# A change to a kernel

A Trainium2 kernel in raw Bass. Each change is traced through the code before it is run; then its result is given, and at the end why.

## The inputs

The reference program's inputs, by name, type and shape:

~~~text
L0_attn_x: float32 [16, 512, 128]
L0_attn_Wq: float32 [128, 128]
L0_attn_bq: float32 [128]
L0_attn_Wk: float32 [128, 128]
L0_attn_bk: float32 [128]
L0_attn_Wv: float32 [128, 128]
L0_attn_bv: float32 [128]
L0_attn_Wo: float32 [128, 128]
L0_attn_bo: float32 [128]
L0_ffn_shared_up: float32 [2, 64, 128]
L0_ffn_shared_down: float32 [2, 128, 64]
L0_ffn_routed_up: float32 [16, 64, 128]
L0_ffn_routed_down: float32 [16, 128, 64]
L0_ffn_router_w: float32 [16, 128]
L1_attn_qw: float16 [128, 128]
L1_attn_kw: float16 [128, 128]
L1_attn_vw: float16 [128, 128]
L1_attn_ow: float16 [128, 128]
L1_ffn_router_w: float32 [128, 8]
L1_ffn_router_b: float32 [8]
L1_ffn_w1: float32 [8, 128, 1024]
L1_ffn_w2: float32 [8, 512, 128]
~~~

## The kernel

This version passes the check below. Parts that the changes do not touch are left out, as marked.

~~~python
from contextlib import ExitStack
import numpy as np
import concourse.bass as bass
from concourse import mybir
ALU = mybir.AluOpType
ACT = mybir.ActivationFunctionType
F32 = mybir.dt.float32
F16 = mybir.dt.float16
BF16 = mybir.dt.bfloat16
I32 = mybir.dt.int32
U32 = mybir.dt.uint32
AX_X = mybir.AxisListType.X
P = 128
B, L, D = 16, 512, 128
NT = L // P
# ... lines 16 to 20 left out
NC = 1 + NR0 * ED // P
KVW = 2 * D + 1 + NR0
E1, F1 = 8, 512
FC = F1 // P
CAP = B * L + P
NTILE = B * NT + E1
RING = 4
SL = 5
U = 6
NTAB = NTILE + U
EPS = 1e-5
EPS_Z = 1e-4
BIG = 256.0
# ... lines 34 to 39 left out
def constants():
    f = np.float32
    t = np.zeros((P, int(KO[-1])), f)
# ... lines 43 to 46 left out
    row = i[:, None] % 64 + 64 * np.arange(2)[None, :]
    upper = np.where(i[None, None, :] > row[:, :, None], -1e10, 0.0)
    lower = np.where(i[None, None, :] < row[:, :, None], -1e10, 0.0)
# ... lines 50 to 65 left out
    put(K_E, np.concatenate([np.arange(E1) * CAP, E1 - np.arange(E1), np.arange(E1 + 1)])[None, :].astype(f))
# ... lines 67 to 72 left out
SLOTS = [[(0, 0, 0, 0), (1, 1, 0, 0)], [(0, 2, 0, 0), (1, 3, 0, 0)],
# ... lines 74 to 78 left out
VALUES = {1: (0, 1), 3: (2, 3), 4: (4,)}
def valued(n):
    return 3 * (n // SL) + (1, 1, 2, 2, 3)[n % SL]
BEGIN = {"gated": 1}
# ... lines 83 to 86 left out
FIRST = placed(
    stats0=[-57.35],
# ... lines 89 to 97 left out
    gT=[-40.05],
    at0T=[-39.05])
SECOND = placed(
    down=[-34.9, -33.5, -33.2, -30.9, -30.85, -30.2, -29.3, -28.65, -27.8],
    gated=[-36.55, -35, -34.1, -33.5, -33.05, -32.45, -29.9, -28.6],
    x1=[-27.4],
    stats1=[-26.25],
    norm1=[-25.65],
    xnT1=[-25.1],
    rope=[-24.3, -23.3],
    parts=[-23.55, -22.35],
    relay=[-20],
    v=[-19.2],
    logits=[-23.65],
    route1=[-20.45],
    expert=[-19.65],
    ranks=[-17.05],
    sort=[-18.25, -17.5, -14.95, -13.45])
ATTENTION = placed(
    score=[0, 0.1, 1.45, 3.05, 7.4, 8.2, 9.25, 10.3, 12.35, 13.05, 13.85, 14.05, 14.6, 14.7, 15.2, 15.35, 15.75,
           16.1, 16.95, 19.25],
    max=[-7.8, -7.8, -7.75, -3.6, -2.85, -2.05, 0.4, 0.75, 1.2, 1.35, 3.45, 4.1, 4.85, 4.9, 5.25, 5.9, 7.1, 8.3, 9.3,
         10.35],
    mparts=[-2.85, 3.3, 8.15, 10.35],
    mrows=[-0.85, 5.2, 10.4, 12.1],
    value=[1.45, 7.5, 9.7, 12.65, 13.95, 14.35, 14.95, 15.65, 17, 19.2, 20.15, 20.2],
# ... lines 124 to 135 stand in the diff
    return TILE0 + STEP * n
LAST += [(tile(n) + 0.05, "load", n + U) for n in range(NTILE - U)]
LAST += [(tile(n - 1) - 0.5, "staged", n) for n in range(NTILE)] + [(tile(n - 1) + 0.3, "rows", n) for n in range(NTILE)]
LAST += [(tile(n - 1) - 0.15, "turned", n) for n in range(NTILE)] + [(tile(n), "hidden", n) for n in range(NTILE)]
LAST += [(tile(n + 1) + 0.15, "outputs", n) for n in range(NTILE)]
# ... lines 141 to 150 stand in the diff
    "gT": ("gT", 1), "at0T": ("at0T", 1), "x1": ("x1", 1), "xnT1": ("xl", 1), "logits": ("logits", 1),
    "rope": ("rope", 2), "v": ("vst", 1), "heads": ("heads", 2), "ranks": ("base", 1), "mrows": ("mrow", G), "mT": ("mT", 1), "out": ("x2", 1),
}
TWO = ("attn0", "rope")
def banks(order):
    turns, free, held = [5, 6, 7], [None] * 8, None
    work, snext = {}, 0
    def take():
        at = turns.pop(0)
        if at == held:
            turns.append(at)
            at = turns.pop(0)
        turns.append(at)
        return at
    for stage in order:
        name, b, i = stage
        if name in ("max", "score"):
            work[stage] = [(snext, free[snext])]
            free[snext] = ("max", b * G * NU + i + 1) if name == "max" else ("exp", b * NS + i + 1)
            free[snext + 1] = free[snext]
            snext = (snext + 2) % 4
        if name == "sums":
            free[4] = "oT", 2 * b + i + 1
        if name == "down" and i == 0:
            held = take()
            work[stage] = [(held, free[held])]
        if name == "down" and i == NC - 1:
            free[held], held = ("yT", b + 1), None
        if name in FREED:
            sem, per = FREED[name]
            work[stage] = []
            for _ in range(2 if name in TWO else 1):
                at = take()
                work[stage].append((at, free[at]))
                free[at] = sem, b * per + i + 1
        if name == "turned":
            if i == 0:
                turns = [7]
            at = take() if i < NBETWEEN else 2
            work[stage] = [(at, free[at])]
            free[at] = "xsT", i + 1
        if name == "hidden":
            at = 5 if i < NBETWEEN or i % 2 else 0
            work[stage] = [(at, free[at])]
            free[at] = free[at + 1] = "glu", i + 1
        if name == "outputs":
            at = take() if i < NBETWEEN else 3 + i % 2
            work[stage] = [(at, free[at])]
            free[at] = "ycopy", i + 1
    return work
def once(names):
    return names.split()
SEMS = once(
    "xnT0_mm kvr_mm up_mm q_mm kv_mm attn0_mm gT_mm at0T_mm downs y_mm xnT1_mm logits_mm qk_mm v_mm ranks_mm "
    "m_mm max_mm score_mm pv oT_mm mT_mm out_mm xsT_mm h_mm yo_mm "
# ... lines 206 to 212 stand in the diff
    pass
def place(nc, ctx, io):
    m = Memory()
    def sb(name, shape, dt=F32, where=ctx):
        return where.enter_context(nc.sbuf_tensor(name, shape, dt))
    m.X = sb("X", [P, B * NT, D])
    m.kc = sb("kc", [P, int(KO[-1])])
    m.base = sb("base", [P, E1])
    m.token = sb("token", [P, NT])
    m.zeros = sb("zeros", [P, D + 2])
    m.qp = [sb(f"qp{i}", [P, HP, L], F16) for i in range(2)]
    m.kp = [sb(f"kp{i}", [P, HP, L], F16) for i in range(2)]
    flow = sb("flow", [P, 2 * NT * H * VW + RING * 2 * L])
    m.vst = [flow[:, i * NT * H * VW:(i + 1) * NT * H * VW].rearrange("p (t h c) -> p t h c", t=NT, h=H) for i in range(2)]
    m.pt = flow[:, 2 * NT * H * VW:].rearrange("p (r c) -> p r c", r=RING)
    m.wo1 = sb("wo1", [P, D])
# ... lines 229 to 237 stand in the diff
    m.mT = sb("mT", [P, L])
    early = sb("early", [P, NC * L + (NC - 1) * L])
    m.hid = early[:, 0:NC * L].rearrange("p (c l) -> p c l", c=NC)
    m.share = early[:, NC * L:]
    m.w1 = early[:, 0:E1 * 2 * F1]
    m.kvr = m.share[:, 0:NT * KVW].rearrange("p (t c) -> p t c", t=NT)
    m.ks = m.share[:, NT * KVW:NT * KVW + 2 * L].rearrange("p (t s d) -> p t s d", t=NT, s=2)
    m.qs = m.share[:, NT * KVW + 2 * L:NT * KVW + 4 * L].rearrange("p (s l) -> p s l", s=2)
    m.gates = m.share.rearrange("p (c l) -> p c l", c=NC - 1)
    with ExitStack() as side:
        m.wq = sb("wq", [P, D], where=side)
        m.wkv = sb("wkv", [P, KVW], where=side)
        m.bkv = sb("bkv", [P, KVW], where=side)
        m.wo = sb("wo", [P, D], where=side)
        m.up = sb("up", [P, NC * P], where=side)
        m.down = sb("down", [P, NC, D], where=side)
        m.cols = sb("cols", [P, 2], where=side)
        m.qk16 = sb("qk16", [P, 4 * D], F16, side)
        m.v16 = sb("v16", [P, D], F16, side)
        m.o16 = sb("o16", [P, D], F16, side)
        m.rw1 = sb("rw1", [P, E1], where=side)
        m.rb1 = sb("rb1", [P, E1], where=side)
        m.trib = sb("trib", [P, P], BF16, side)
        m.oneb = sb("oneb", [P, P], BF16, side)
        m.neghalf = sb("neghalf", [P, NT], where=side)
        m.st = sb("st", [P, 2, NT, 6], where=side)
# ... lines 264 to 266 left out
        m.xn = [sb(f"xn{n}", [P, NT, D + 2 * n], where=side) for n in range(2)]
        m.xnT = [sb(f"xnT{n}", [P, L], where=side) for n in range(2)]
        m.ra = sb("ra", [P, L], where=side)
        m.qT = sb("qT", [P, L], where=side)
        m.kvm = sb("kvm", [P, 2, D + H], where=side)
        m.den = sb("den", [P, NT, H], where=side)
        m.rden = sb("rden", [P, NT, H], where=side)
        m.parts = sb("parts", [P, 2, L], F16, side)
        m.at0 = sb("at0", [P, NT, H, HD], where=side)
        m.at0T = sb("at0T", [P, L], where=side)
        m.sm = sb("sm", [P, 3, NT], where=side)
        m.e0 = sb("e0", [P, NT, NR0], where=side)
        m.px = sb("px", [P, NT, NR0 + NSENT], where=side)
        m.top = sb("top", [P, NT, 8], where=side)
        m.rest = sb("rest", [P, NT, NR0 + NSENT], where=side)
        m.gate = sb("gate", [P, NT, NR0], where=side)
        m.yT = sb("yT", [P, L], where=side)
        m.gT = m.yT[0:NR0, :]
        m.xh, m.xl = m.parts[:, 0, :], m.parts[:, 1, :]
        m.rb = sb("rb", [P, L], where=side)
        m.qkh = sb("qkh", [P, 2, L], F16, side)
        m.qkl = sb("qkl", [P, 2, L], F16, side)
        m.lg1 = sb("lg1", [P, NT, E1], where=side)
        m.s1 = sb("s1", [P, 5, NT], where=side)
        m.e1 = sb("e1", [P, NT, E1], where=side)
        m.p1 = sb("p1", [P, NT, E1], where=side)
# ... lines 293 to 299 stand in the diff
    m.rowu = sb("rowu", [P, U], U32)
    m.jr = sb("jr", [P, 4, NTAB])
    m.ji = sb("ji", [P, 3, NTAB], I32)
    m.xsb = sb("xsb", [P, U, D + 2])
    m.x2g = sb("x2g", [P, U, D])
    m.xsT = sb("xsT", [P, 2, P])
    m.w1s = sb("w1s", [P, WS, 2 * F1])
    both = m.w1s[:, :, :].rearrange("p w f -> p (w f)")[:, 0:2 * (E1 + 1) * NTAB].rearrange("p (k e j) -> p k e j", k=2, j=NTAB)
    m.ja, m.jb = both[:, 0], both[:, 1]
    m.tanh = sb("tanh", [P, 2, F1])
    m.act1 = sb("act1", [P, 2, F1])
    m.ysb = sb("ysb", [P, U, D])
    m.PS = ctx.enter_context(nc.psum_tensor("PS", [P, 8, L], F32))
# ... lines 313 to 321 stand in the diff
    return m
def const(m, i):
    return m.kc[:, int(KO[i]):int(KO[i + 1])]
WS = 3
NW, NWUP, NWREST = 3, 3, 9
LATE = 2
NOROW = 2 * B * L
def tensor_program(nc, m, s, order, work):
    pe = nc.tensor
    ident = const(m, K_ID)
    def bank(stage, n=0):
        i, freed = work[stage][n]
        if freed:
            pe.wait_ge(s[freed[0]], freed[1])
        return m.PS[:, i, :]
    def turn(ps, src, done):
        for t in range(NT):
            ins = pe.transpose(ps[:, t * P:(t + 1) * P], src(t), ident)
        ins.then_inc(s[done], 1)
    def xnT0(b, i):
        if b == 0:
            pe.wait_ge(s["d_w"], 16 * NW)
        pe.wait_ge(s["norm0"], b + 1)
        turn(bank(("xnT0", b, i)), lambda t: m.xn[0][:, t, :], "xnT0_mm")
    def kvr(b, t):
        if t == 0:
            pe.wait_ge(s["xnT0"], b + 1)
        ps = bank(("kvr", b, t))
# ... lines 350 to 355 left out
        ps = bank(("up", b, c))
# ... lines 357 to 361 left out
        ps = bank(("q", b, i))
# ... lines 363 to 365 left out
        ps = bank(("kv", b, i))
# ... lines 367 to 371 left out
    def attn0(b, i):
        pe.wait_ge(s["kv"], b + 1)
        pe.wait_ge(s["qs"], b + 1)
        got = [bank(("attn0", b, i), n) for n in range(2)]
        for t in range(NT):
            for sc in range(2):
                ins = pe.matmul(got[t // 2][:, t % 2 * 256:t % 2 * 256 + D + H], m.qs[:, sc, t * P:(t + 1) * P],
                                m.kvm[:, sc, :], start=(sc == 0), stop=(sc == 1))
        ins.then_inc(s["attn0_mm"], 1)
    def gT(b, i):
        pe.wait_ge(s["gate"], b + 1)
        ps = bank(("gT", b, i))
# ... lines 384 to 389 left out
    def down(b, c):
# ... lines 391 to 396 left out
        else:
            pe.wait_ge(s["gated"], b * (NC - 1) + c)
# ... lines 399 to 401 left out
    def x1(b, i):
        pe.wait_ge(s["yT"], b + 1)
        turn(bank(("x1", b, i)), lambda t: m.yT[:, t * P:(t + 1) * P], "y_mm")
    def xnT1(b, i):
        pe.wait_ge(s["norm1"], b + 1)
        turn(bank(("xnT1", b, i)), lambda t: m.xn[1][:, t, 0:D], "xnT1_mm")
    def logits(b, i):
        pe.wait_ge(s["xh"], b + 1)
        ps = bank(("logits", b, i))
# ... lines 411 to 413 left out
    def rope(b, n):
        pe.wait_ge(s["xl"], b + 1)
        for sw in range(2):
            ps = bank(("rope", b, n), sw)
# ... lines 418 to 420 left out
    def v(b, i):
        ps = bank(("v", b, i))
# ... lines 423 to 426 left out
        ins.then_inc(s["v_mm"], 1)
    def ranks(b, i):
# ... lines 429 to 431 left out
        ps = bank(("ranks", b, i))
# ... lines 433 to 438 left out
        ins.then_inc(s["ranks_mm"], 1)
    def score_banks(stage):
        i, freed = work[stage][0]
# ... lines 442 to 445 left out
        at = 64 * (h % 2)
        return tensor[b % 2][at:at + MROW + 2, h // 2, columns]
    def masks(ps, places, side, done):
        for half in range(2):
            for k in range(2):
                first, last = places[k][0] // P, places[k][-1] // P
                o = ps[:, k, :].rearrange("p (a c) -> p a c", c=P)[:, first:last + 1:max(last - first, 1), 64 * half:64 * half + 64]
                rows = slice(64 * k, 64 * k + 64)
                ins = pe.matmul(o, m.negb[rows, side, half, :],
                                m.eyeb[rows, :].unsqueeze(1).to_broadcast([64, len(places[k]), 64]),
                                start=False, stop=(half == 1), skip_group_check=True)
        ins.then_inc(s[done], 1)
    def maxima(b, i):
# ... lines 459 to 465 left out
        ps = score_banks(("max", b, i))
# ... lines 467 to 470 left out
        masks(ps, [[o + qt * P for bank, _, qt, o in MAXIMA[n] if bank == k] for k in range(2)], 1, "max_mm")
    def mrows(b, g):
        pe.wait_ge(s["mparts"], b * G + g + 1)
        ps = bank(("mrows", b, g)).bitcast(F16)
        for t in range(NT):
            ins = pe.transpose(ps[:, t * P:(t + 1) * P], m.mt[:, g % 2, t, :], m.identh[:, :])
        ins.then_inc(s["m_mm"], 1)
    def scores(b, u):
# ... lines 479 to 481 left out
        ps = score_banks(("score", b, u))
# ... lines 483 to 487 left out
    def value(b, u):
        g = u // SL
        pe.wait_ge(s["kept"], b * NS + u + 1)
# ... lines 491 to 495 left out
        parts = [(n, *part) for n in VALUES[u % SL] for part in SLOTS[n]]
        for n, k, j, kt, o in sorted(parts, key=lambda part: part[3]):
# ... lines 498 to 510 left out
        ps = bank(("out", b, i))
# ... lines 512 to 514 left out
    def turned(_, n):
        pe.wait_ge(s[f"d_xs{n % U}"], 16 * (n // U + 1))
        ps = bank(("turned", 0, n))
        pe.transpose(ps[:, 0:P], m.xsb[:, n % U, 0:D], ident).then_inc(s["xsT_mm"], 1)
    def hidden(_, n):
# ... lines 520 to 522 left out
        at = work[("hidden", 0, n)][0][0]
# ... lines 524 to 527 left out
    def outputs(_, n):
# ... lines 529 to 532 left out
        ps = bank(("outputs", 0, n))
        for c in range(FC):
            ins = pe.matmul(ps[:, 0:D], m.act1[:, n % 2, c * P:(c + 1) * P], m.w2[:, bass.ds(off + c * D, D)],
                            start=(c == 0), stop=(c == FC - 1))
        ins.then_inc(s["yo_mm"], 1)
    share = dict(xnT0=xnT0, kvr=kvr, up=up, q=q, kv=kv, attn0=attn0, gT=gT, at0T=at0T, down=down, x1=x1, xnT1=xnT1,
                 logits=logits, rope=rope, v=v, ranks=ranks, max=maxima, mrows=mrows, score=scores, value=value,
                 heads=heads, mT=mT, out=out, turned=turned, hidden=hidden, outputs=outputs)
    for name, b, i in order:
        if name in share:
            share[name](b, i)
def scalar_program(nc, m, s, order, work):
    act = nc.scalar
    def wk(stage, n=0):
        return m.PS[:, work[stage][n][0], :]
# ... lines 548 to 555 left out
    def q(b, i):
        act.wait_ge(s["q_mm"], b + 1)
        if b:
            act.wait_ge(s["qs"], b)
# ... lines 560 to 563 left out
    def gT(b, i):
# ... lines 565 to 567 left out
        act.copy(m.gT, wk(("gT", b, i))[0:NR0, :]).then_inc(s["gT"], 1)
# ... lines 569 to 578 left out
        ps = wk(("xnT1", b, i))
        act.copy(m.xh, ps)
        act.copy(m.xnT[1][:, :], ps).then_inc(s["xh"], 1)
    def parts(b, n):
        act.wait_ge(s["rotated"], 2 * b + n + 1)
# ... lines 584 to 586 left out
    def v(b, i):
        act.wait_ge(s["v_mm"], b + 1)
        if b < 2:
            act.wait_ge(s["fills"], 4)
        else:
            act.wait_ge(s["pv"], 3 * G * (b - 1))
        for half in range(2):
            src = wk(("v", b, i)).rearrange("p (t h d) -> p t h d", d=32, t=NT)[:, :, half::2, :]
            to = m.vst[b % 2][:, :, :, 16 * half:16 * half + HD].rearrange("p t (g j) d -> p t g j d", j=4)
            ins = act.copy(to[:, :, half::2, :, :], src.rearrange("p t g (j d) -> p t g j d", d=HD))
# ... lines 597 to 602 left out
        ps = wk(("mrows", b, g)).bitcast(F16)
# ... lines 604 to 608 left out
    def scores(b, u):
# ... lines 610 to 613 left out
        i = work[("score", b, u)][0][0]
# ... lines 615 to 624 left out
    def staged(_, n):
        if n == 0:
            act.wait_ge(s["tables"], 1)
# ... lines 628 to 631 left out
        act.copy(m.w1s[:, n % WS, :], m.w1[:, bass.ds(off, 2 * F1)]).then_inc(s["staged"], 1)
    def turned(_, n):
# ... lines 634 to 637 left out
    def hidden(_, n):
# ... lines 639 to 642 left out
    def casts(_, i):
# ... lines 644 to 650 left out
    share = dict(casts=casts, xnT0=xnT0, up=up, q=q, route0=route0, gT=gT, at0T=at0T, down=down, xnT1=xnT1, parts=parts,
                 v=v, route1=route1, mrows=mrows, score=scores, sums=sums, mT=mT, staged=staged, turned=turned,
                 hidden=hidden)
    for name, b, i in order:
        if name in share:
            share[name](b, i)
def vector_program(nc, m, s, order, work):
    dve = nc.vector
    chain = [0]
    def wk(stage, n=0):
        return m.PS[:, work[stage][n][0], :]
    def alone():
        dve.sem_inc(s["junk"], 1)
    def then(ins):
        chain[0] += 1
        ins.then_inc(s["chain"], 1)
        dve.wait_ge(s["chain"], chain[0])
    def stats(n, b):
        xt = m.X[:, b * NT:(b + 1) * NT, :]
        alone()
# ... lines 671 to 673 left out
        alone()
# ... lines 675 to 677 left out
    def normalize(n, b):
        xt = m.X[:, b * NT:(b + 1) * NT, :]
        dve.wait_ge(s[f"rstd{n}"], b + 1)
        for t in range(NT):
            ins = dve.tensor_scalar(m.xn[n][:, t, 0:D], xt[:, t, :], m.mv[:, n, t, 0:1], m.rstd[:, n, t:t + 1],
                                    ALU.subtract, ALU.mult)
        ins.then_inc(s[f"norm{n}"], 1)
    def stats0(b, i):
# ... lines 686 to 696 left out
    def norm1(b, i):
        if b:
            dve.wait_ge(s["xnT1_mm"], b)
            dve.wait_ge(s["d_sorted"], 16 * NT * b)
        normalize(1, b)
    def kvr(b, t):
        dve.wait_ge(s["kvr_mm"], b * NT + t + 1)
        if t == 0 and b:
            dve.wait_ge(s["gated"], (NC - 1) * b)
        dve.tensor_tensor(m.kvr[:, t, :], wk(("kvr", b, t))[:, 0:KVW], m.bkv[:, :], ALU.add).then_inc(s["kvr"], 1)
        dve.wait_ge(s["kvr"], b * NT + t + 1)
        for sc in range(2):
            ins = dve.tensor_scalar(m.ks[:, t, sc, :], m.kvr[:, t, 0:D], 0.0,
                                    const(m, K_SC)[:, sc * NT + t:sc * NT + t + 1], ALU.max, ALU.mult)
        ins.then_inc(s["ks"], 1)
    def kv(b, i):
        dve.wait_ge(s["kv_mm"], b + 1)
        ps = wk(("kv", b, i))
        if b:
            dve.wait_ge(s["attn0_mm"], b)
        for sc in range(2):
            dve.tensor_tensor(m.kvm[:, sc, 0:D], ps[:, sc * 256:sc * 256 + D], const(m, K_BD), ALU.mult)
            ins = dve.tensor_scalar(m.kvm[:, sc, D:], const(m, K_BH), ps[:, sc * 256 + D:sc * 256 + D + 1], None, ALU.mult)
        ins.then_inc(s["kv"], 1)
    def shifted(src, width, ex, done):
        then(dve.tensor_reduce(m.sm[:, 0, :], src, AX_X, ALU.max))
        dve.tensor_tensor(ex, src, m.sm[:, 0, :].unsqueeze(2).to_broadcast([P, NT, width]),
                          ALU.subtract).then_inc(s[done], 1)
    def shares(ex, width, out):
        then(dve.tensor_reduce(m.sm[:, 1, :], ex, AX_X, ALU.add))
        then(dve.reciprocal(m.sm[:, 2, :], m.sm[:, 1, :]))
        return dve.tensor_tensor(out, ex, m.sm[:, 2, :].unsqueeze(2).to_broadcast([P, NT, width]), ALU.mult)
# ... lines 729 to 731 left out
    def gate(b, i):
        dve.wait_ge(s["e0"], b + 1)
        if b == 0:
            dve.wait_ge(s["fills"], 1)
        then(shares(m.e0[:, :, :], NR0, m.px[:, :, 0:NR0]))
        alone()
# ... lines 738 to 741 left out
        alone()
# ... lines 743 to 747 left out
        dve.tensor_tensor(m.gate[:, :, :], m.px[:, :, 0:NR0], m.rest[:, :, 0:NR0], ALU.subtract).then_inc(s["gate"], 1)
    def attn0(b, i):
# ... lines 750 to 758 left out
        for n in range(2):
            o = got[n].rearrange("p (t c) -> p t c", t=2)[:, :, 0:D].rearrange("p t (h d) -> p t h d", h=H)
            r = m.rden[:, 2 * n:2 * n + 2, :].unsqueeze(3).to_broadcast([P, 2, H, HD])
            ins = dve.tensor_tensor(m.at0[:, 2 * n:2 * n + 2, :, :], o, r, ALU.mult)
        ins.then_inc(s["at0"], 1)
    def x1(b, i):
        xt = m.X[:, b * NT:(b + 1) * NT, :]
        dve.wait_ge(s["y_mm"], b + 1)
        dve.tensor_tensor(xt, xt, wk(("x1", b, i)).rearrange("p (t d) -> p t d", t=NT), ALU.add).then_inc(s["x1"], 1)
    def stats1(b, i):
        dve.wait_ge(s["x1"], b + 1)
        stats(1, b)
    def xnT1(b, i):
        dve.wait_ge(s["xh"], b + 1)
        dve.tensor_tensor(m.xl, wk(("xnT1", b, i)), m.xh, ALU.subtract).then_inc(s["xl"], 1)
# ... lines 774 to 777 left out
    def rope(b, n):
# ... lines 779 to 781 left out
        dve.tensor_tensor(m.ra[:, :], wk(("rope", b, n), 0), const(m, K_RC), ALU.mult)
        dve.wait_ge(s["qk_mm"], 2 * (2 * b + n) + 2)
        dve.tensor_tensor(m.rb[:, :], wk(("rope", b, n), 1), const(m, K_RS), ALU.mult).then_inc(s["rope"], 1)
    def parts(b, n):
# ... lines 786 to 788 left out
        dve.tensor_tensor(m.qkl[:, n, :], m.ra[:, :], m.qkh[:, n, :], ALU.subtract).then_inc(s["low"], 1)
# ... lines 790 to 796 left out
    def expert(b, i):
        dve.wait_ge(s["e1"], b + 1)
        if b:
            dve.wait_ge(s["d_sorted"], 16 * NT * b)
        then(shares(m.e1[:, :, :], E1, m.p1[:, :, :]))
        dve.tensor_reduce(m.s1[:, 3, :], m.p1[:, :, :], AX_X, ALU.max)
        then(dve.tensor_reduce(m.xn[1][:, :, D + 1], m.p1[:, :, :], AX_X, ALU.max))
        desc = m.kc[:, int(KO[K_E]) + E1:int(KO[K_E]) + 2 * E1].unsqueeze(1).to_broadcast([P, NT, E1])
        then(dve.tensor_tensor(m.rk[:, :, :], m.p1[:, :, :], m.s1[:, 3, :].unsqueeze(2).to_broadcast([P, NT, E1]),
                               ALU.is_equal))
        then(dve.tensor_tensor(m.rk[:, :, :], m.rk[:, :, :], desc, ALU.mult))
        then(dve.tensor_reduce(m.s1[:, 4, :], m.rk[:, :, :], AX_X, ALU.max))
        if b:
            dve.wait_ge(s["ranks_mm"], b)
        first = m.s1[:, 4, :].unsqueeze(2).to_broadcast([P, NT, E1])
        dve.tensor_tensor(m.ohb[:, :, :], first, desc, ALU.is_equal)
        dve.tensor_tensor(m.oh[:, :, :], first, desc, ALU.is_equal).then_inc(s["onehot"], 1)
    def ranks(b, i):
        ps = wk(("ranks", b, i))
        dve.wait_ge(s["ranks_mm"], b + 1)
        dve.wait_ge(s["onehot"], b + 1)
        then(dve.tensor_tensor(m.rk[:, :, :], ps[:, 0:NT * E1].rearrange("p (t e) -> p t e", t=NT),
                               m.base[:, :].unsqueeze(1).to_broadcast([P, NT, E1]), ALU.add))
        dve.tensor_tensor(m.base[:, :], m.base[:, :], ps[:, NT * E1:(NT + 1) * E1], ALU.add).then_inc(s["base"], 1)
        then(dve.tensor_tensor(m.rk[:, :, :], m.rk[:, :, :], m.oh[:, :, :], ALU.mult))
        dve.tensor_scalar(m.token[:, :], m.token[:, :], float(L), None, ALU.add)
        then(dve.tensor_reduce(m.s1[:, 2, :], m.rk[:, :, :], AX_X, ALU.add))
# ... lines 824 to 844 stand in the diff
        n = b * G + g
        dve.wait_ge(s["max"], (n + 1) * NU)
        if n < 2:
# ... lines 848 to 859 stand in the diff
        if b or i:
            dve.wait_ge(s["heads"], 2 * b + i)
        then(dve.reciprocal(m.rsum[:, :, :], o[:, :, :, HD]))
        if i == 0 and b:
            dve.wait_ge(s["mT_mm"], b)
        r = m.rsum[:, :, :].unsqueeze(3).to_broadcast([P, NT, 8, HD])
        dve.tensor_tensor(m.merged[:, :, i, :, :], o[:, :, :, 0:HD], r, ALU.mult).then_inc(s["heads"], 1)
    def out(b, i):
        xt = m.X[:, b * NT:(b + 1) * NT, :]
        ps = wk(("out", b, i)).rearrange("p (t d) -> p t d", t=NT)
        dve.wait_ge(s["out_mm"], b + 1)
# ... lines 871 to 877 stand in the diff
        idx9 = m.kc[:, int(KO[K_E]) + 2 * E1:int(KO[K_E + 1])]
        ti, tf, ja, jb, jr, ji = m.ti, m.tf, m.ja, m.jb, m.jr, m.ji
        jj = const(m, K_J).unsqueeze(1).to_broadcast([P, E1 + 1, NTAB])
        def over_j(v):
            return v.unsqueeze(2).to_broadcast([P, E1 + 1, NTAB])
        if k == 0:
            dve.wait_ge(s["vst"], B)
            dve.wait_ge(s["d_sorted"], 16 * NT * B)
            dve.tensor_copy(ti[:, 0, 0:E1], m.base[:, :]).then_inc(s["rowzero"], 1)
            then(dve.tensor_tensor(tf[:, 0, 0:E1], m.base[:, :], E, ALU.subtract))
            then(dve.tensor_scalar(tf[:, 0, 0:E1], tf[:, 0, 0:E1], float(P - 1), None, ALU.add))
            then(dve.tensor_copy(ti[:, 1, 0:E1], tf[:, 0, 0:E1]))
            then(dve.tensor_scalar(ti[:, 2, 0:E1], ti[:, 1, 0:E1], 7, None, ALU.arith_shift_right))
            then(dve.tensor_copy(tf[:, 1, 0:E1], ti[:, 2, 0:E1]))
            then(dve.memset(tf[:, 2, 0:1], 0.0))
        elif k == 1:
            for e in range(E1):
                then(dve.tensor_tensor(tf[:, 2, e + 1:e + 2], tf[:, 2, e:e + 1], tf[:, 1, e:e + 1], ALU.add))
            then(dve.memset(tf[:, 3, :], 1e9))
            then(dve.tensor_copy(tf[:, 3, 0:E1], tf[:, 2, 1:E1 + 1]))
        elif k == 2:
            then(dve.tensor_tensor(ja, jj, over_j(tf[:, 2, :]), ALU.is_ge))
            then(dve.tensor_tensor(jb, jj, over_j(tf[:, 3, :]), ALU.is_lt))
            then(dve.tensor_tensor(ja, ja, jb, ALU.mult))
        elif k == 3:
            then(dve.tensor_tensor(jb, ja, over_j(idx9), ALU.mult))
            then(dve.tensor_reduce(jr[:, 0, :], jb.rearrange("p e j -> p j e"), AX_X, ALU.add))
        elif k == 4:
            then(dve.tensor_tensor(jb, ja, over_j(tf[:, 2, :]), ALU.mult))
            then(dve.tensor_reduce(jr[:, 1, :], jb.rearrange("p e j -> p j e"), AX_X, ALU.add))
        else:
            then(dve.tensor_tensor(jr[:, 1, :], const(m, K_J), jr[:, 1, :], ALU.subtract))
            then(dve.tensor_scalar(jr[:, 1, :], jr[:, 1, :], float(P), None, ALU.mult))
            then(dve.scalar_tensor_tensor(out=jr[:, 2, :], in0=jr[:, 0, :], scalar=float(CAP), in1=jr[:, 1, :],
                                          op0=ALU.mult, op1=ALU.add))
            then(dve.tensor_scalar(jr[:, 3, :], jr[:, 2, :], float(E1 * CAP), None, ALU.min))
            then(dve.tensor_scalar(jr[:, 0, :], jr[:, 0, :], float(E1 - 1), float(2 * F1), ALU.min, ALU.mult))
            then(dve.tensor_copy(ji[:, 0, :], jr[:, 0, :]))
            then(dve.tensor_scalar(ji[:, 1, :], ji[:, 0, :], 1, None, ALU.arith_shift_right))
            dve.tensor_copy(ji[:, 2, :], jr[:, 3, :]).then_inc(s["tables"], 1)
    def hidden(_, n):
        at = work[("hidden", 0, n)][0][0]
# ... lines 920 to 922 left out
        dve.scalar_tensor_tensor(out=m.tanh[:, n % 2, :], in0=m.tanh[:, n % 2, :], scalar=1.0, in1=m.PS[:, at, :],
                                 op0=ALU.add, op1=ALU.mult).then_inc(s["silu"], 1)
        dve.wait_ge(s["silu"], n + 1)
        dve.scalar_tensor_tensor(out=m.act1[:, n % 2, :], in0=m.tanh[:, n % 2, :], scalar=0.5, in1=m.PS[:, at + 1, :],
                                 op0=ALU.mult, op1=ALU.mult).then_inc(s["glu"], 1)
    def rows(_, n):
        u = n % U
        dve.wait_ge(s[f"d_xs{u}"], 16 * (n // U + 1))
        if n >= U:
            dve.wait_ge(s[f"d_ys{u}"], 16 * (n // U))
        dve.tensor_copy(m.rowu[:, u:u + 1], m.xsb[:, u, D:D + 1]).then_inc(s["rows"], 1)
    def outputs(_, n):
        u = n % U
        dve.wait_ge(s["yo_mm"], n + 1)
        dve.wait_ge(s[f"d_xg{u}"], 16 * (n // U + 1))
        if n >= U:
            dve.wait_ge(s[f"d_ys{u}"], 16 * (n // U))
        dve.scalar_tensor_tensor(out=m.ysb[:, u, :], in0=wk(("outputs", 0, n))[:, 0:D], scalar=m.xsb[:, u, D + 1:D + 2],
                                 in1=m.x2g[:, u, :], op0=ALU.mult, op1=ALU.add).then_inc(s["ycopy"], 1)
    share = dict(stats0=stats0, norm0=norm0, norm1=norm1, kvr=kvr, kv=kv, route0=route0, gate=gate, attn0=attn0, x1=x1,
                 stats1=stats1, xnT1=xnT1, logits=logits, rope=rope, parts=parts, route1=route1, expert=expert,
                 ranks=ranks, max=maxima, mparts=mparts, heads=heads, out=out, tables=tables, hidden=hidden,
                 rows=rows, outputs=outputs)
    for name, b, i in order:
        if name in share:
            share[name](b, i)
def pool_program(nc, m, s, order, work):
    pool = nc.gpsimd
    def alone():
        pool.sem_inc(s["junk"], 1)
# ... lines 953 to 957 left out
    def stats0(b, i):
        stats(0, b)
    def stats1(b, i):
        stats(1, b)
    def q(b, i):
        pool.wait_ge(s["q"], b + 1)
        if b == 0:
            pool.wait_ge(s["d_wq"], 16)
        pool.tensor_tensor(m.qs[:, 0, :], m.qT[:, :], const(m, K_SINB), ALU.mult)
        pool.tensor_tensor(m.qs[:, 1, :], m.qT[:, :], const(m, K_COSB), ALU.mult).then_inc(s["qs"], 1)
    def gated(b, c):
        pool.wait_ge(s[f"d_gates{(c - 1) // (NC // 2)}"], 32 * (b + 1))
        pool.wait_ge(s["up"], b * NC + c + 1)
        pool.tensor_tensor(m.hid[:, c, :], m.hid[:, c, :], m.gates[:, c - 1, :], ALU.mult).then_inc(s["gated"], 1)
    def scores(b, u):
        n = b * NS + u
        pool.wait_ge(s["exp"], n + 1)
        at = [o for bank, _, _, o in SLOTS[u % SL] if bank == 0]
        tiles = m.pt[:, n % RING, :].rearrange("p (t c) -> p t c", c=P)
        if at[-1] == 3 * P:
            diagonal = [tiles[:, o // P::NT, :] for o in at]
        else:
            diagonal = [tiles[:, ::NT // len(at), :]]
        for part in diagonal:
            ins = pool.affine_select(part, part, [[0, part.shape[1]], [1, P]], ALU.is_ge, nothing, base=0, channel_multiplier=-1)
        ins.then_inc(s["kept"], 1)
    def rope(b, n):
        pool.wait_ge(s["rope"], 2 * b + n + 1)
        pool.tensor_tensor(m.ra[:, :], m.ra[:, :], m.rb[:, :], ALU.add).then_inc(s["rotated"], 1)
    def sort(b, t):
# ... lines 988 to 1012 stand in the diff
        pool.wait_ge(s["rows"], n + 1)
        alone()
        pool.indirect_dma_start(m.out_r, bass.IndirectOffsetOnAxis(ap=m.rowu[:, u:u + 1], axis=0), m.ysb[:, u, :], None,
                                bounds_check=B * L - 1, oob_is_err=False).then_inc(s[f"d_ys{u}"], 16)
    def early(_, i):
        pool.memset(m.neghalf[:, :], -0.5)
    def fill(_, k):
        if k == 0:
            pool.memset(m.px[:, :, NR0:], -1.0)
            pool.memset(m.zeros[:, :], 0.0).then_inc(s["fills"], 1)
            pool.wait_ge(s["fills"], 1)
            pool.memset(m.zeros[:, D:D + 1], float(NOROW))
            pool.memset(m.mt[:, :, :, :], 0.0).then_inc(s["fills"], 1)
        elif k == 1:
            pool.memset(m.vst[0][:, :, :, :], 0.0)
            pool.memset(m.vst[1][:, :, :, :], 0.0).then_inc(s["fills"], 1)
            pool.wait_ge(s["fills"], 3)
            for i in range(2):
                for half in range(2):
                    ones = m.vst[i][:, :, :, 16 * half + HD:16 * half + HD + 1].rearrange("p t (g j) d -> p t g j d", j=4)
# ... lines 1033 to 1039 stand in the diff
        if name in share:
            share[name](b, i)
    pool.wait_ge(s["x2"], B)
    for u in range(U):
        pool.wait_ge(s[f"d_ys{u}"], 16 * (NTILE // U))
    for b in range(B - LATE, B):
        pool.dma_start(m.out_d[:, b], m.X[:, b * NT:(b + 1) * NT, :], accum_op=ALU.add).then_inc(s["d_out"], 16)
    pool.wait_ge(s["d_out"], 16 * LATE)
def sync_program(nc, m, s, io, order):
    sp = nc.sync
    def gT(b, i):
        sp.wait_ge(s["gT"], b + 1)
        if b:
            sp.wait_ge(s["d_gates0"], 32 * b)
            sp.wait_ge(s["d_gates1"], 32 * b)
        sp.dma_start(m.gate_d, m.gT).then_inc(s["d_gate"], 16)
        sp.wait_ge(s["d_gate"], 16 * (b + 1))
        sp.wait_ge(s["attn0_mm"], b + 1)
        sp.wait_ge(s["gate"], b + 1)
        for c in range(0, NC - 1, NC // 2):
            for i in range(2):
                src = m.gate_d.rearrange("(c i) l -> i c l", i=2)[i, c:c + NC // 2].unsqueeze(0).to_broadcast([ED, NC // 2, L])
                sp.dma_start(m.gates[i * ED:(i + 1) * ED, c:c + NC // 2, :], src).then_inc(s[f"d_gates{c // (NC // 2)}"], 16)
    def parts(b, n):
        sp.wait_ge(s["low"], 2 * b + n + 1)
        if b:
            sp.wait_ge(s["d_relayed"], 16 * 10 * b)
        for c, src in enumerate((m.qkh, m.qkl, m.qkh)[:2 + n]):
            sp.dma_start(m.relay[n][:, c, :, :], src[:, n, :]).then_inc(s["d_relay" + "qk"[n]], 16)
    def relayed(b, i):
        if b >= 2:
            sp.wait_ge(s["score_mm"], NS * (b - 1))
        else:
            sp.wait_ge(s["fills"], 2)
        nothing = m.zeros[0:2, 0:D].bitcast(F16).unsqueeze(1).to_broadcast([2, HP * L // (2 * D), 2 * D])
        for k in range(2):
            at = 64 * k + MROW
            rows = m.qp[b % 2][at:at + 2, :, :].rearrange("r h l -> r (h l)").rearrange("r (a c) -> r a c", c=2 * D)
            sp.dma_start(rows, nothing).then_inc(s["d_relayed"], 16)
        for n in range(2):
            sp.wait_ge(s["d_relay" + "qk"[n]], 16 * (2 + n) * (b + 1))
            for half in range(2):
                for k in range(2):
                    first = half if n else 0
                    src = m.relay[n][k::2, first:first + 2, :, :].rearrange("h c d l -> (c d) h l")
                    at = 64 * k + 2 * HD * half
                    sp.dma_start((m.qp, m.kp)[n][b % 2][at:at + 2 * HD, :, :], src).then_inc(s["d_relayed"], 16)
    def w1(_, i):
        sp.wait_ge(s["downs"], B)
        sp.wait_ge(s["gated"], (NC - 1) * B)
        sp.dma_start(m.w1, io["w1"]).then_inc(s["d_w1"], 16)
    def w2(_, i):
        sp.wait_ge(s["v_mm"], B)
        sp.wait_ge(s["vst"], B)
        sp.wait_ge(s["ranks_mm"], B)
        sp.wait_ge(s["slots"], B)
        sp.wait_ge(s["d_sorted"], 16 * NT * B)
        sp.dma_start(m.w2[:, :], io["w2"]).then_inc(s["d_w2"], 16)
    def pads(_, i):
        sp.wait_ge(s["rowzero"], 1)
        for e in range(E1):
            row = sp.value_load(m.ti[0:1, 0, e:e + 1], min_val=0, max_val=E1 * CAP - P)
            sp.dma_start(m.xs_d[bass.ds(row, P), :], m.zeros[:, :]).then_inc(s["d_pad"], 16)
        sp.dma_start(m.xs_d[E1 * CAP:E1 * CAP + P, :], m.zeros[:, :]).then_inc(s["d_pad"], 16)
    def load(_, n):
        u = n % U
# ... lines 1106 to 1125 stand in the diff
    sp.dma_start(m.X[:, 0:NT, :], m.x_d[:, 0]).then_inc(s["d_x"], 16)
    consts(K_ID, K_BH, "d_w")
    for to, name in ((m.wkv, "wkv"), (m.bkv, "bkv")):
        sp.dma_start(to[:, :], io[name]).then_inc(s["d_w"], 16)
    for to, name in ((m.wq, "wq"), (m.cols, "cols"), (m.up, "up")):
        sp.dma_start(to[:, :], io[name]).then_inc(s["d_wup"], 16)
    consts(K_SINB, K_COSB, "d_wq")
    sp.dma_start(m.X[:, NT:2 * NT, :], m.x_d[:, 1]).then_inc(s["d_nextx"], 16)
    sp.dma_start(m.down[:, :, :], io["down"]).then_inc(s["d_wrest"], 16)
    for to, name in ((m.wo, "wo"), (m.qk16, "qk16"), (m.rw1, "rw1"), (m.rb1, "rb1"), (m.v16, "v16"), (m.o16, "o16")):
        sp.dma_start(to[:, :], io[name]).then_inc(s["d_wrest"], 16)
    consts(K_NEG, K_ONE, "d_wrest")
    consts(K_RC, K_J, "d_wrest")
    for i in range(2):
        for half in range(2):
            at = 64 * half + MROW
            sp.dma_start(m.kp[i][at:at + 2, :, :].rearrange("r h l -> r (h l)"), io["big"]).then_inc(s["d_big"], 16)
    sp.dma_start(m.X[:, 2 * NT:, :], m.x_d[:, 2:].rearrange("p b t d -> p (b t) d")).then_inc(s["d_restx"], 16)
    for name, b, i in order:
        if name in share:
            share[name](b, i)
def program(nc, io):
    order = stages()
    work = banks(order)
    with ExitStack() as ctx:
        s = {n: ctx.enter_context(nc.semaphore("s_" + n)) for n in SEMS + ["junk"]}
# ... lines 1152 to 1157 left out
_INS = [("x", (B, L, D), "float32"), ("consts", (P, int(KO[-1])), "float32"), ("wkv", (P, KVW), "float32"),
# ... lines 1159 to 1163 left out
        ("w1", (P, E1 * 2 * F1), "float32"), ("w2", (P, E1 * FC * D), "float32")]
def build(nc):
    io = {n: nc.dram_tensor("in_" + n, list(s), mybir.dt.from_np(np.dtype(d)), kind="ExternalInput").ap()
          for n, s, d in _INS}
    io["out"] = nc.dram_tensor("out_y", [B, L, D], F32, kind="ExternalOutput").ap()
    program(nc, io)
def layouts(a):
# ... lines 1171 to 1176 left out
    rows = lambda v: np.broadcast_to(v[None, :], (P, v.size))
    by_place = lambda w: w.reshape(2, 2, 4, HD, D).transpose(0, 2, 1, 3, 4).reshape(D, D)
    return {
        "x": a["L0_attn_x"], "consts": constants(), "big": np.full((2, HP * L), BIG, np.float16),
        "wkv": np.concatenate([a["L0_attn_Wk"].T, a["L0_attn_Wv"].T, np.zeros((D, 1), f), a["L0_ffn_router_w"].T], 1),
        "bkv": rows(np.concatenate([a["L0_attn_bk"], a["L0_attn_bv"], np.ones(1, f), np.zeros(NR0, f)])),
# ... lines 1183 to 1185 left out
        "v16": a["L1_attn_vw"], "o16": by_place(a["L1_attn_ow"]), "rw1": a["L1_ffn_router_w"], "rb1": rows(a["L1_ffn_router_b"]),
        "w1": a["L1_ffn_w1"].transpose(1, 0, 2).reshape(P, -1),
        "w2": a["L1_ffn_w2"].reshape(E1, FC, P, D).transpose(2, 0, 1, 3).reshape(P, -1),
# ... lines 1189 to 1197 left out
~~~

## The check

Each version is built for the chip and then run in the instruction-level simulator with its race detector on. The run must end, and the outputs must be finite and agree with the reference within bounds. A version can fail by a data race, a semaphore race, a deadlock, NaN or inf, wrong values, a read of memory that it has not written, or a refusal by the build. The simulator fills memory that was never written with NaN and refuses most reads of bytes that still belong to an earlier tile.

## Change 1, to the kernel above

~~~diff
--- before.py
+++ after.py
@@ -124,12 +124,11 @@
     sums=[14.4, 20.45],
     heads=[14.85, 21.25],
     mT=[22.85],
-    out=[24.55])
-KEEP = [(max(at for at, name, _ in SECOND if name == "x1") + 0.5, "keep", 0),
-        (max(at for at, name, _ in ATTENTION if name == "out") + 0.5, "keep", 1)]
+    out=[24.55],
+    sort2=[26, 27, 28, 29])
 OPENING = [FIRST + SECOND + ATTENTION, FIRST + SECOND + ATTENTION]
 START = [(-60, "early", 0), (-46, "fill", 0), (-45.9, "fill", 1), (-42.9, "casts", 0)]
-LAST = [(-19.5, "w1", 0), (-4.5, "w2", 0), (-13, "spares", 0)] + [(-12.4 + 1.2 * k, "tables", k) for k in range(6)]
+LAST = [(-19.5, "w1", 0), (-4.5, "w2", 0),] + [(-12.4 + 1.2 * k, "tables", k) for k in range(6)]
 LAST += [(-11, "pads", 0)] + [(-5, "load", n) for n in range(U)]
 TILE0, STEP = 0, 1.3
 def tile(n):
@@ -141,10 +140,9 @@
 NBETWEEN = sum(tile(n) < max(at for at, *_ in ATTENTION) + 2 * STEP for n in range(NTILE))
 def stages():
     out = [(NS * b + at, name, b, i) for b in range(B)
-           for at, name, i in (OPENING[b] if b < len(OPENING) else FIRST + SECOND + ATTENTION) + KEEP]
+           for at, name, i in (OPENING[b] if b < len(OPENING) else FIRST + SECOND + ATTENTION)]
     out += [(at, name, 0, i) for at, name, i in START]
     out += [(NS * (B - 1) + at, name, 0, i) for at, name, i in LAST]
-    out = [stage for stage in out if stage[1] != "keep" or (stage[2] >= B - LATE) == (stage[3] == 0)]
     return [tuple(stage) for _, *stage in sorted(out, key=lambda stage: stage[0])]
 FREED = {
     "xnT0": ("xnT0", 1), "kvr": ("kvr", NT), "up": ("up", NC), "q": ("q", 1), "kv": ("kv", 1), "attn0": ("at0", 1),
@@ -206,7 +204,7 @@
     "casts xnT0 up q gT at0T e0 yT xh high vst e1 mrow exp oT mT xsT staged tanh ycopy "
     "mean0 mean1 norm0 norm1 kvr ks kv px gate at0 x1 xl logits rope low onehot base slots mparts sub0 sub1 "
     "max heads x2 tables rowzero silu glu chain "
-    "fills kept var0 var1 rstd0 rstd1 qs gated rotated noaT spare rows zero "
+    "fills kept var0 var1 rstd0 rstd1 qs gated rotated rows "
     "d_x d_nextx d_big d_w d_wup d_wq d_wrest d_restx d_gate d_gates0 d_gates1 d_relayq d_relayk d_relayed d_sorted d_w1 d_w2 d_pad d_x1 d_x2 d_out"
 ) + [f"d_{kind}{u}" for kind in ("xs", "xg", "ys") for u in range(U)]
 class Memory:
@@ -229,9 +227,9 @@
     m.eyeb = sb("eyeb", [P, P // 2], BF16)
     m.identh = sb("identh", [P, P], F16)
     m.negb = sb("negb", [P, 2, 2, P], BF16)
-    m.nm = sb("nm", [P, 2, NT, 4])
+    m.nm = sb("nm", [P, 2, NT, 2, 2])
     m.mt = sb("mt", [P, 2, NT, P], F16)
-    m.nms = sb("nms", [P, NT, 2, 2])
+    m.slotu = sb("slotu", [P, B * NT], U32)
     m.oT = sb("oT", [P, L])
     m.rsum = sb("rsum", [P, NT, 8])
     m.merged = sb("merged", [P, NT, 2, 8, HD])
@@ -293,7 +291,6 @@
         m.oh = sb("oh", [P, NT, E1], where=side)
         m.ohb = sb("ohb", [P, NT, E1], BF16, side)
         m.rk = sb("rk", [P, NT, E1], where=side)
-        m.slotu = sb("slotu", [P, NT], U32, side)
     m.w2 = sb("w2", [P, E1 * FC * D])
     m.ti = sb("ti", [P, 4, E1 + 1], I32)
     m.tf = sb("tf", [P, 6, E1 + 1])
@@ -313,9 +310,8 @@
     m.relay = [nc.dram_tensor("relay_" + n, [H, k, HD, L], F16, kind="Internal").ap() for n, k in (("q", 2), ("k", 3))]
     m.gate_d = nc.dram_tensor("gate_rows", [NR0, L], F32, kind="Internal").ap()
     m.xs_d = nc.dram_tensor("xs", [(E1 + 1) * CAP, D + 2], F32, kind="Internal").ap()
-    m.x2_d = nc.dram_tensor("x2", [B * L, D], F32, kind="Internal").ap()
+    m.x2_d = nc.dram_tensor("x2", [(E1 + 1) * CAP, D], F32, kind="Internal").ap()
     m.x_d = io["x"].rearrange("b (t p) d -> p b t d", p=P)
-    m.x2_b = m.x2_d.rearrange("(b t p) d -> p b t d", t=NT, p=P)
     m.out_d = io["out"].rearrange("b (t p) d -> p b t d", p=P)
     m.out_r = io["out"].rearrange("b l d -> (b l) d")
     m.PV = 4
@@ -824,21 +820,21 @@
         if b:
             dve.wait_ge(s["d_sorted"], 16 * NT * b)
         dve.tensor_copy(m.xn[1][:, :, D], m.token[:, :])
-        dve.tensor_copy(m.slotu[:, :], m.s1[:, 2, :]).then_inc(s["slots"], 1)
+        dve.tensor_copy(m.slotu[:, b * NT:(b + 1) * NT], m.s1[:, 2, :]).then_inc(s["slots"], 1)
     def maxima(b, i):
         g, n = divmod(i, NU)
         bank = work[("max", b, i)][0][0]
         ps = m.PS[:, bank:bank + 2, :]
-        nm = m.nm[:, g % 2, :, :]
+        nm = m.nm[:, g % 2, :, :, :]
         dve.wait_ge(s["max_mm"], b * G * NU + i + 1)
         if n < 2:
-            dve.tensor_reduce(nm[:, 3, 2 * n:2 * n + 2], ps, AX_X, ALU.max, negate=True).then_inc(s["max"], 1)
+            dve.tensor_reduce(nm[:, 3, :, n], ps, AX_X, ALU.max, negate=True).then_inc(s["max"], 1)
         elif n < 4:
-            dve.tensor_reduce(nm[:, 2, 2 * n - 4:2 * n - 2], ps[:, :, 0:3 * P], AX_X, ALU.max, negate=True)
-            dve.tensor_reduce(nm[:, 0, 2 * n - 4:2 * n - 2], ps[:, :, 3 * P:], AX_X, ALU.max,
+            dve.tensor_reduce(nm[:, 2, :, n - 2], ps[:, :, 0:3 * P], AX_X, ALU.max, negate=True)
+            dve.tensor_reduce(nm[:, 0, :, n - 2], ps[:, :, 3 * P:], AX_X, ALU.max,
                               negate=True).then_inc(s["max"], 1)
         else:
-            dve.tensor_reduce(nm[:, 1, :].rearrange("p (c k) -> p k c", k=2),
+            dve.tensor_reduce(nm[:, 1, :, :],
                               ps.rearrange("p k (c q) -> p k c q", c=2), AX_X, ALU.max,
                               negate=True).then_inc(s["max"], 1)
     def mparts(b, g):
@@ -848,12 +844,11 @@
             dve.wait_ge(s["fills"], 2)
         else:
             dve.wait_ge(s["m_mm"], n - 1)
-        mt = m.mt[:, g % 2, :, :].rearrange("p t (k x r) -> p t k x r", k=2, x=2)
-        nm = m.nm[:, g % 2, :, :].rearrange("p t (x k) -> p t k x", k=2)
-        dve.tensor_scalar(mt[:, :, :, :, 0], nm, 1.0 / BIG, None, ALU.mult)
-        then(dve.tensor_scalar(m.nms[:, :, :, :], nm, 1.0 / BIG, None, ALU.mult))
-        dve.tensor_tensor(mt[:, :, :, :, 1], m.nms[:, :, :, :], mt[:, :, :, :, 0],
-                          ALU.subtract).then_inc(s["mparts"], 1)
+        mt = m.mt[:, g % 2, :, :].rearrange("p t (h r) -> p (t h) r", h=4)
+        nm = m.nm[:, g % 2, :, :, :].rearrange("p t k x -> p (t k x)")
+        then(dve.tensor_scalar(mt[:, :, 0], nm, 1.0 / BIG, None, ALU.mult))
+        dve.scalar_tensor_tensor(out=mt[:, :, 1], in0=nm, scalar=1.0 / BIG, in1=mt[:, :, 0], op0=ALU.mult,
+                                 op1=ALU.subtract).then_inc(s["mparts"], 1)
     def heads(b, i):
         o = wk(("heads", b, i)).rearrange("p (t h c) -> p t h c", t=NT, h=8)
         dve.wait_ge(s["oT_mm"], 2 * b + i + 1)
@@ -871,7 +866,7 @@
         if b < B - LATE:
             dve.tensor_tensor(xt, xt, ps, ALU.add).then_inc(s["x2"], 1)
         else:
-            dve.wait_ge(s["d_x1"], 16 * (b - (B - LATE) + 1))
+            dve.wait_ge(s["d_x1"], 16 * NT * (b - (B - LATE) + 1))
             dve.tensor_copy(xt, ps).then_inc(s["x2"], 1)
     def tables(_, k):
         E = m.kc[:, int(KO[K_E]):int(KO[K_E]) + E1]
@@ -988,25 +983,18 @@
         if t == 0:
             pool.wait_ge(s["slots"], b + 1)
             alone()
-        pool.indirect_dma_start(m.xs_d, bass.IndirectOffsetOnAxis(ap=m.slotu[:, t:t + 1], axis=0),
-                                m.xn[1][:, t, :], None).then_inc(s["d_sorted"], 16)
-    def spares(_, i):
-        pool.wait_ge(s["v_mm"], B)
-        pool.wait_ge(s["ranks_mm"], B)
-        pool.wait_ge(s["d_relayk"], 48 * B)
-        pool.memset(m.x2g[:, :, :], 0.0).then_inc(s["spare"], 1)
-    def rows(_, n):
-        u = n % U
-        if n == 0:
-            pool.wait_ge(s["spare"], 1)
-            pool.wait_ge(s["d_x2"], 16 * (B - LATE))
-            pool.wait_ge(s["d_x1"], 16 * LATE)
-        if n >= U:
-            pool.wait_ge(s["ycopy"], n - U + 1)
-        pool.wait_ge(s["rows"], n + 1)
-        alone()
-        pool.indirect_dma_start(m.x2g[:, u, :], None, m.x2_d, bass.IndirectOffsetOnAxis(ap=m.rowu[:, u:u + 1], axis=0),
-                                bounds_check=B * L - 1, oob_is_err=False).then_inc(s[f"d_xg{u}"], 16)
+        at = bass.IndirectOffsetOnAxis(ap=m.slotu[:, b * NT + t:b * NT + t + 1], axis=0)
+        pool.indirect_dma_start(m.xs_d, at, m.xn[1][:, t, :], None).then_inc(s["d_sorted"], 16)
+        if b >= B - LATE:
+            pool.indirect_dma_start(m.x2_d, at, m.X[:, b * NT + t, :], None).then_inc(s["d_x1"], 16)
+    def sort2(b, t):
+        if b >= B - LATE:
+            return
+        if t == 0:
+            pool.wait_ge(s["x2"], b + 1)
+            alone()
+        at = bass.IndirectOffsetOnAxis(ap=m.slotu[:, b * NT + t:b * NT + t + 1], axis=0)
+        pool.indirect_dma_start(m.x2_d, at, m.X[:, b * NT + t, :], None).then_inc(s["d_x2"], 16)
     def outputs(_, n):
         u = n % U
         pool.wait_ge(s["ycopy"], n + 1)
@@ -1033,7 +1021,7 @@
                     for t in range(NT):
                         ins = pool.memset(ones[:, t, half::2, :, :], 1.0)
             ins.then_inc(s["fills"], 1)
-    share = dict(early=early, fill=fill, stats0=stats0, stats1=stats1, q=q, gated=gated, score=scores, rope=rope, sort=sort, spares=spares, rows=rows,
+    share = dict(early=early, fill=fill, stats0=stats0, stats1=stats1, q=q, gated=gated, score=scores, rope=rope, sort=sort, sort2=sort2,
                  outputs=outputs)
     nothing = pool.to_reg(0.0)
     for name, b, i in order:
@@ -1106,20 +1094,19 @@
         if n == 0:
             sp.wait_ge(s["d_pad"], 16 * (E1 + 1))
             sp.wait_ge(s["tables"], 1)
+            sp.wait_ge(s["d_x1"], 16 * NT * LATE)
+            sp.wait_ge(s["d_x2"], 16 * NT * (B - LATE))
+            sp.wait_ge(s["v_mm"], B)
+            sp.wait_ge(s["ranks_mm"], B)
+            sp.wait_ge(s["d_relayk"], 48 * B)
         if n >= U:
             sp.wait_ge(s["xsT_mm"], n - U + 1)
             sp.wait_ge(s["rows"], n - U + 1)
             sp.wait_ge(s["ycopy"], n - U + 1)
         row = sp.value_load(m.ji[0:1, 2, n:n + 1], min_val=0, max_val=E1 * CAP)
         sp.dma_start(m.xsb[:, u, :], m.xs_d[bass.ds(row, P), :]).then_inc(s[f"d_xs{u}"], 16)
-    def keep(b, late):
-        src = m.X[:, b * NT:(b + 1) * NT, :]
-        if late:
-            sp.wait_ge(s["x2"], b + 1)
-        else:
-            sp.wait_ge(s["x1"], b + 1)
-        sp.dma_start(m.x2_b[:, b], src).then_inc(s["d_x2" if late else "d_x1"], 16)
-    share = dict(gT=gT, parts=parts, relay=relayed, keep=keep, w1=w1, w2=w2, pads=pads, load=load)
+        sp.dma_start(m.x2g[:, u, :], m.x2_d[bass.ds(row, P), :]).then_inc(s[f"d_xg{u}"], 16)
+    share = dict(gT=gT, parts=parts, relay=relayed, w1=w1, w2=w2, pads=pads, load=load)
     def consts(first, last, done):
         a, z = int(KO[first]), int(KO[last + 1])
         sp.dma_start(m.kc[:, a:z], io["consts"][:, a:z]).then_inc(s[done], 16)
~~~

### Trace

1. The hunks, in order.
- Schedule: `keep` and `spares` go; `sort2=[26, 27, 28, 29]` joins ATTENTION. `NBETWEEN` reads the largest ATTENTION place, so it moves.
- Semaphores `noaT`, `spare` and `zero` are dropped.
- `nm` becomes `[P, 2, NT, 2, 2]`, `nms` goes, and `slotu` becomes persistent with B*NT = 64 columns.
- `x2_d` becomes `[(E1+1)*CAP, D]`, indexed by sorted slot; `x2_b` goes.
- `maxima` and `mparts` use the new layout.
- `out` waits for `16 * NT * (...)` on `d_x1`.
- Pool: `sort` also scatters X for the last two batches, `sort2` scatters the others, and `spares` and the `rows` gather go.
- SP: `load` gains five waits and a load of `x2g` from `x2_d`.

2. Layout of the maxima. Is any value put elsewhere? Before, `nm[:, 3, 2*n:2*n+2]` held position x*2+k with x = n and k the bank, and `mparts` viewed it as `t k x`. Now `nm[:, 3, :, n]` stores k, x directly. n = 2 and 3 use x = n-2 = 0 and 1, matching the old offsets 0 and 2. n = 4 writes `nm[:, 1, :, :]` from `p k c q`, with c as x. The target view `(h r)` with h = 4 has r = 32, so h = 2k+x starts at 64k+32x, as before. The layouts agree.

3. `mparts` arithmetic. The first op writes fp16 nm/256 inside `then`, so the DVE waits for its completion before the next op reads `mt[:, :, 0]`. The second computes nm/256 minus that high part. Both inputs are in SBUF, on partitions from 0. This is the old value without the `nms` copy, and `then` covers the same-engine read-after-write that the Trainium skill (VectorE: DVE Perf Modes) says needs a semaphore.

4. `slotu` lifetime. Batch b writes columns 4b..4b+3, then raises `slots`. `sort(b)` waits for `slots` b+1. `sort2(b)` comes later on the same Pool program and reads the same columns. Batch b+1 writes columns 4b+4..4b+7, so nothing overwrites b's indices. `slotu` was last in the `side` block, so its removal moves no earlier side tensor. Persistent growth is 256 - 64 = 192 bytes per partition; the total cannot be formed, because KO is left out.

5. X in the late batches. `sort(14)` scatters X after `slots` reaches 15, behind `x1(14)` on the DVE. `out(14)` overwrites X after `d_x1` >= 64, and `out(15)` after 128. Four scatters of 16 per batch give those totals. Can batch 15 fill the 64? `score` has 20 places, so with NS = 20 `sort(15)` stands at 1.75..6.55 relative to batch 14, and `out(14)` at 24.55. The scatters of batch 15 therefore stand ahead of that wait in the order. Before `slots` 16, the DVE passes `d_sorted` 16*NT*15 = 960, which covers batch 14's `xs` scatters. The t = 3 scatter of X is issued after the last of those and is not covered by that wait. The Trainium skill (DMA: Bandwidth & Descriptors) warns that two DMAs in flight on one semaphore may fill such a count together. In practice six more places of work and a long attention phase separate the events. The earlier `keep(14)` and `keep(15)` also shared the semaphore, with `keep(15)` at -6.9 relative to batch 14, ahead of the wait for 16. That leaves a risk rather than a certain failure.

6. X in batches 0 to 13. `sort2(b)` waits for `x2` b+1, and `out(b)` raises `x2` on its final add. X of that batch is not written again. At t = 0 it waits, and t = 1..3 follow the same wait. In total 14*4*16 = 896 increments reach `d_x2`, equal to `16 * NT * (B - LATE)`.

7. Does `load(0)` deadlock? It stands at 300-5 = 295. The last `sort2(13)` stands at 260+29 = 289, behind `out(13)` at 284.55. `sort(15)` ends at 286.55, `v(15)` is at 280.8 and `parts(15)` on SP at 277.65. All producers come earlier in the order. `w2`, at 295.5, follows and is not needed by them. No cycle is seen.

8. Waits removed with `spares` and the gather. `spares` waited for `v_mm`, `ranks_mm` and `d_relayk` before writing `x2g` over former side memory. `load(0)` carries the same three. Reuse of `x2g[u]` waits for `ycopy` n-U+1; for n = 6 that is 1, from `outputs(0)`, its reader. The wait in `outputs` for `d_xg{u}` at 16*(n//U+1) matches one increment per load. `rowu` still has its reuse wait on `d_ys`.

9. `NBETWEEN`. The old limit is 24.55 + 2.6 = 27.15, giving n = 0..20, or 21 tiles. The new limit is 31.6, giving 25 tiles. `banks` still records each freed semaphore, so tiles 21..24 stay on bank 5 and turn bank 7 with waits. This costs time only.

10. Contents of `x2_d`. Who writes each row that `load` reads? `load(n)` reads 128 rows from `ji[0, 2, n]`. For `xs_d`, `pads` writes zeros in P rows after each expert's last slot, and in `E1 * CAP:E1 * CAP + P`. No printed line does that for `x2_d`: its only writers are the scatters in `sort` and `sort2`, one row per real token, 16*4*128 = 8192 rows.

11. Is an unwritten row always reached? NTILE = 72. The experts' tiles number at most floor((8192 + 8*127)/128) = 71, so at least one entry lies past the last real tile. `jr[:, 3]` is clamped by `min` to `E1*CAP`. That tile reads `x2_d[E1*CAP : E1*CAP+128]`, where expert slots do not reach. Partial tiles add more such rows.

12. Are those values harmless? `pads` gives the rows NOROW = 16384 > B*L-1, so the final scatter skips them and the outputs stay clean. Before that, `outputs` computes `ysb = yo * xsb[D+1] + x2g` over all 128 partitions. With `xsb[D+1]` zero, the add of NaN from `x2g` gives NaN on the DVE. The removed `memset(m.x2g, 0.0)` kept out-of-range rows finite; the new load overwrites `x2g` with unfilled DRAM and nothing clears it.

13. Forecast. The certain finding is step 12: never-written DRAM rows come in as NaN and meet arithmetic on every input. The shared `d_x1` count in step 5 is only possible. Discarding the rows at the last scatter could still save the version if only final outputs were inspected, but the check also covers NaN on the way. Failure by NaN is expected in `outputs`, with an unwritten-read report as the near alternative.

Verdict before the run: it produces NaN or inf (chance of passing: 27 in 100).

### Result

The version produced NaN or inf.

~~~text
NonfiniteError: x2 has 11520 nan elements, 70.3125%
~~~

## Trying a fix

Steps 10 to 12 name it: `x2` is `x2_d`, and 11520 / 128 = 90 unwritten rows of the 128 that one `load` reads, evidently a partly filled tile. `pads` must fill those rows, clear of the scatters. Step 5's shared `d_x1` count is ordered too.

~~~diff
--- before.py
+++ after.py
@@ -983,4 +983,6 @@
         if t == 0:
             pool.wait_ge(s["slots"], b + 1)
+            if b > B - LATE:
+                pool.wait_ge(s["d_x1"], 16 * NT * (b - (B - LATE)))
             alone()
         at = bass.IndirectOffsetOnAxis(ap=m.slotu[:, b * NT + t:b * NT + t + 1], axis=0)
@@ -1086,15 +1088,17 @@
     def pads(_, i):
         sp.wait_ge(s["rowzero"], 1)
+        sp.wait_ge(s["d_x1"], 16 * NT * LATE)
+        sp.wait_ge(s["d_x2"], 16 * NT * (B - LATE))
         for e in range(E1):
             row = sp.value_load(m.ti[0:1, 0, e:e + 1], min_val=0, max_val=E1 * CAP - P)
             sp.dma_start(m.xs_d[bass.ds(row, P), :], m.zeros[:, :]).then_inc(s["d_pad"], 16)
+            sp.dma_start(m.x2_d[bass.ds(row, P), :], m.zeros[:, 0:D]).then_inc(s["d_pad"], 16)
         sp.dma_start(m.xs_d[E1 * CAP:E1 * CAP + P, :], m.zeros[:, :]).then_inc(s["d_pad"], 16)
+        sp.dma_start(m.x2_d[E1 * CAP:E1 * CAP + P, :], m.zeros[:, 0:D]).then_inc(s["d_pad"], 16)
     def load(_, n):
         u = n % U
         if n == 0:
-            sp.wait_ge(s["d_pad"], 16 * (E1 + 1))
+            sp.wait_ge(s["d_pad"], 32 * (E1 + 1))
             sp.wait_ge(s["tables"], 1)
-            sp.wait_ge(s["d_x1"], 16 * NT * LATE)
-            sp.wait_ge(s["d_x2"], 16 * NT * (B - LATE))
             sp.wait_ge(s["v_mm"], B)
             sp.wait_ge(s["ranks_mm"], B)
~~~

Every row that `load` can read now has a token or a zero, and `d_pad` counts 18 transfers. The two scatter waits move from `load` to `pads`, which stands at 289, after their producers, so no cycle appears. `sort(15)` now follows the batch 14 increments that `out(14)` counts. The remaining risk is a race over `x2g` or the reused side memory, which the NaN stop may have hidden. Chance of passing: 77 in 100.

The patched version passed the check.

The pass confirms that zeros in those rows end the NaN; the patched version was not run on a chip. For the check, the patch cures the fault. It also adds order: the pad ranges lie past each expert's last token, so the `d_x1` and `d_x2` waits moved into `pads` give up an overlap with the scatters.

## Why change 1 failed

The check's rule decides: the simulator fills unwritten memory with NaN, so a block load needs a writer for each row that it covers. Before the change, the gather took `rowu` with `bounds_check=B * L - 1`, which skipped pad rows, and `pool.memset(m.x2g[:, :, :], 0.0)` kept those rows finite. By the code a chip's output would be unharmed: the last scatter drops pad rows by their `NOROW`.

On a chip. Only the checker objects to this; by the code and the pages no harm to the result on a chip follows (not run).

The trace in hindsight. The forecast of the failure was right; steps 10 to 12 decided it.

Step 13 is false in "Failure by NaN is expected in `outputs`": the message names `x2`, so the stop is likely at the DMA in `load`, before that arithmetic. Step 5 is false in "six more places of work": `sort(15)` ends at 6.55 and `out(14)` stands at 24.55, 18 places later.

The patched version orders the shared `d_x1` count of step 5: an increment that a wait does not count is safe once it follows those that the wait counts. No run reported a race there.

To carry over. When a row-by-row gather with a bounds check is replaced by a block load from a table in slot order, list every row that the block covers and find its writer, padding rows and the spare block past the last slot included.
